# A change to a kernel

A Trainium2 kernel in raw Bass. Each change is traced through the code before it is run; then its result is given, and at the end why.

## The inputs

The reference program's inputs, by name, type and shape:

~~~text
x: float32 [32, 128, 128]
ctx_1024: float32 [32, 128, 128]
g_xattn: float32 [4]
g_ffn: float32 [4]
L0_xattn_Wq: float32 [128, 1024]
L0_xattn_bq: float32 [1024]
L0_xattn_Wk: float32 [128, 1024]
L0_xattn_bk: float32 [1024]
L0_xattn_Wv: float32 [128, 1024]
L0_xattn_bv: float32 [1024]
L0_xattn_Wo: float32 [1024, 128]
L0_xattn_bo: float32 [128]
L0_ffn_gate_w: float32 [8, 128]
L0_ffn_w1: float32 [8, 128, 128]
L0_ffn_b1: float32 [8, 128]
L0_ffn_w2: float32 [8, 128, 128]
L0_ffn_b2: float32 [8, 128]
L0_ffn_w3: float32 [8, 128, 128]
L0_ffn_b3: float32 [8, 128]
L0_ffn_sw1: float32 [256, 128]
L0_ffn_sw2: float32 [256, 128]
L0_ffn_sw3: float32 [128, 256]
L1_xattn_igate_kernel: float32 [384, 4]
L1_xattn_igate_bias: float32 [4]
L1_xattn_fgate_kernel: float32 [384, 4]
L1_xattn_fgate_bias: float32 [4]
L1_xattn_rms_scale: float32 [32]
L1_ffn_gate_w: float32 [8, 128]
L1_ffn_lb_bias: float32 [8]
L1_ffn_expert_gate_w: float32 [8, 64, 128]
L1_ffn_expert_up_w: float32 [8, 64, 128]
L1_ffn_expert_down_w: float32 [8, 128, 64]
L1_ffn_shared_gate_w: float32 [128, 128]
L1_ffn_shared_up_w: float32 [128, 128]
L1_ffn_shared_down_w: float32 [128, 128]
L2_xattn_ln_m_g: float32 [128]
L2_xattn_ln_m_b: float32 [128]
L2_xattn_ln_l_g: float32 [128]
L2_xattn_ln_l_b: float32 [128]
L2_xattn_Wq: float32 [128, 1024]
L2_xattn_Wkv: float32 [128, 2048]
L2_xattn_Wout: float32 [1024, 128]
L2_ffn_router_w: float32 [8, 128]
L2_ffn_router_b: float32 [8]
L2_ffn_fc1_w: float32 [8, 512, 128]
L2_ffn_fc1_b: float32 [8, 512]
L2_ffn_fc2_w: float32 [8, 128, 512]
L2_ffn_fc2_b: float32 [8, 128]
L2_ffn_layer_scale: float32 [8, 128]
L3_xattn_Wq: float32 [128, 128]
L3_xattn_Wk: float32 [128, 128]
L3_ffn_ln1_weight: float32 [128]
L3_ffn_ln1_bias: float32 [128]
L3_ffn_ln2_weight: float32 [128]
L3_ffn_ln2_bias: float32 [128]
L3_ffn_qkv_weight: float32 [192, 128]
L3_ffn_proj_weight: float32 [128, 128]
L3_ffn_router_weight: float32 [128, 8]
L3_ffn_moe_w1: float32 [8, 128, 256]
L3_ffn_moe_w2: float32 [8, 256, 128]
~~~

## The kernel

This version passes the check below. Parts that the changes do not touch are left out, as marked.

~~~python
from contextlib import ExitStack
import numpy as np
import concourse.bass as bass
from concourse import mybir
F32 = mybir.dt.float32
BF16 = mybir.dt.bfloat16
ALU = mybir.AluOpType
ACT = mybir.ActivationFunctionType
AX = mybir.AxisListType
ds = bass.ds
P = 128
NB = 32
D = 128
G4 = 4
NG = NB // G4
E = 8
BANK = 512
LN_EPS = 1e-5
class Chain:
    def __init__(self, eng, sem, base=0):
        self.eng, self.sem, self.base, self.n = eng, sem, base, 0
    def __call__(self, ins):
        ins.then_inc(self.sem, 1)
        self.n += 1
        self.eng.wait_ge(self.sem, self.base + self.n)
    def steps(self, n):
        assert self.n == n, (self.n, n)
def wait_apart(eng, sem):
    eng.sem_inc(sem, 1)
def per_row(ap, n):
    return ap.unsqueeze(2).to_broadcast([ap.shape[0], ap.shape[1], n])
def per_group(ap, n):
    return ap.unsqueeze(1).to_broadcast([ap.shape[0], n, ap.shape[1]])
# ... lines 34 to 36 left out
    def __init__(self, held):
        self.sems, self.held = [], held
class Space:
    def __init__(self, nc, ctx, name, k=None):
        self.nc, self.ctx, self.name = nc, ctx, name
        self.sem_ctx = ctx
        if k is not None:
            self.sem_ctx = k.finals.enter_context(ExitStack())
            k.stages.append(Stage(self.sem_ctx))
            self.stage = k.stages[-1]
    def sb(self, name, shape, dt=F32):
        return self.ctx.enter_context(self.nc.sbuf_tensor(f"{self.name}_{name}", shape, dt))
    def ps(self, name, shape, dt=F32):
        return self.ctx.enter_context(self.nc.psum_tensor(f"{self.name}_{name}_ps", shape, dt))
    def sem(self, name):
        sem = self.sem_ctx.enter_context(self.nc.semaphore(f"{self.name}_{name}"))
        if self.sem_ctx is not self.ctx:
            self.stage.sems.append(sem)
        return sem
# ... lines 56 to 60 left out
    last = k.stages[0].sems
    @block.sync
    def _(sp):
        for sem in last:
            sp.sem_clear(sem)
class Fetched:
    def __init__(self, s, k, name):
        k.fetches.append(self)
        self.arrived, self.loads, self.started = s.sem(f"{name}_weights"), [], False
# ... lines 70 to 74 left out
        for tile, src in self.loads:
            eng.dma_start(tile, src).then_inc(self.arrived, 16)
    def wait(self, eng):
        eng.wait_ge(self.arrived, 16 * len(self.loads))
class KeysAhead:
    def __init__(self, s, k, tiles, banks, slots):
        self.k, self.tiles, self.banks = k, tiles, banks
        self.kept = [s.sb(f"keys_kept{i}", [P, BANK]) for i in range(slots)]
        self.projected, self.taken = s.sem("keys_projected"), s.sem("keys_taken")
        self.stored = [s.sem(f"keys_stored{i}") for i in range(slots)]
# ... lines 85 to 110 left out
    def part(start, *shape, arena=arena):
        size = int(np.prod(shape))
        letters = "abc"[:len(shape)]
        flat = arena[:, start:start + size]
        if len(shape) == 1:
            return flat
        names = " ".join(letters)
        return flat.rearrange(f"p ({names}) -> p {names}", **dict(zip(letters, shape)))
# ... lines 119 to 125 left out
    f.w1, f.w2, f.w3 = (f.add(part(i * E * P, E, P, arena=arena2), d[f"L0_w{i + 1}T"]) for i in range(3))
    f.sw1, f.sw2, f.sw3 = (f.add(part((3 * E + 2 * i) * P, 2, P, arena=arena2), d[f"L0_sw{i + 1}T"]) for i in range(3))
    f.b1, f.b2, f.b3 = (f.add(s.sb(f"l0f_b{i}", [P, E])[:, :], d[f"L0_b{i}T"]) for i in (1, 2, 3))
# ... lines 129 to 139 left out
    f.w1, f.w2 = (f.add(part(E * D + i * E * 4 * P, E, 4, P), d[f"L2_w{i + 1}T"]) for i in range(2))
    f.scale_all = f.add(part(0, E, D), d["L2_ffn_layer_scale"].partition_broadcast(P))
    f.b1 = f.add(s.sb("l2f_b1", [P, E, 4])[:, :, :], d["L2_b1T"])
    f.scale8 = f.add(s.sb("l2f_scale8", [E, D])[:, :], d["L2_ffn_layer_scale"])
    f.bias8 = f.add(s.sb("l2f_bias8", [E, D])[:, :], d["L2_ffn_fc2_b"])
    f.router_bias = f.add(s.sb("l2f_router_bias", [P, E])[:, :], d["L2_ffn_router_b"].partition_broadcast(P))
# ... lines 146 to 153 left out
    f.w1, f.w2 = (f.add(part(E * D + i * E * 4 * P, E, 2, P), d[f"L3_w{i + 1}T"]) for i in range(2))
# ... lines 155 to 158 left out
    f.rows = f.add(part(0, NB, D), d["ctx"].rearrange("b p d -> p b d"))
def normalise(nc, k, name, source="x", twice=False, gain=None, shift=None, gate_w=None, logits=None, arriving=None,
              fetch=(), gains=None, attended=None):
    with ExitStack() as ctx:
        s = Space(nc, ctx, name, k)
        raw = {"x": k.x, "rows": k.rows}[source]
        stats = s.sb("stats", [P, NB, 6])
        mean, var, dif, rstd, rstd2, veps, veps2, shift_by = (s.sb(n, [P, NB]) for n in (
            "mean", "var", "dif", "rstd", "rstd2", "veps", "veps2", "shift_by"))
        halves = [slice(0, NB // 2), slice(NB // 2, NB)]
        powers = 2 if twice else 1
        scale = rstd2 if twice else rstd
# ... lines 171 to 175 left out
        BANKS = 4
        turned_ps = [s.ps(f"turned{i}", [P, BANK]) for i in range(BANKS)]
        logit_ps = [s.ps(f"logit{i}", [P, BANK]) for i in range(2)]
# ... lines 179 to 270 left out
                def route(g):
                    pe.wait_ge(evacuated, g + 1)
                    for t in range(g * G4, (g + 1) * G4):
                        at = t % (NB // 2)
                        ins = pe.matmul(logit_ps[t // (NB // 2)][:, at * E:(at + 1) * E], k.cols[:, t * P:(t + 1) * P],
                                        gate_w, start=True, stop=True)
                    ins.then_inc(logit_mm, 1)
# ... lines 278 to 346 left out
def normalise_measured(nc, k, name, twice=False, gain=None, shift=None, keep_rows=False, gate_w=None, columns=None,
# ... lines 348 to 350 left out
    with ExitStack() as ctx:
        s = Space(nc, ctx, name, k)
        mean, var, dif, scale, veps, shift_by = (s.sb(n, [P, NB]) for n in ("mean", "var", "dif", "scale", "veps", "shift_by"))
        parts = [slice(i, i + 2 * G4) for i in range(0, NB, 2 * G4)]
# ... lines 355 to 357 left out
        BANKS = 4
        WARM = 0 if gate_w is None else 24
        turned_ps = [s.ps(f"turned{i}", [P, BANK]) for i in range(BANKS)]
        logit_ps = [s.ps(f"logit{i}", [P, BANK]) for i in range(2)]
        warm_ps = s.ps("warm", [P, BANK])
        (chain, veps_ready, rstd_ready, scale_ready, normed, act_normed, turned, evacuated, logit_mm, logit_out) = (
            s.sem(n) for n in ("chain", "veps_ready", "rstd_ready", "scale_ready", "normed", "act_normed", "turned",
                               "evacuated", "logit_mm", "logit_out"))
# ... lines 366 to 418 left out
                def route(g):
                    pe.wait_ge(evacuated, g + 1)
                    for t in range(g * G4, (g + 1) * G4):
                        at = t % (NB // 2)
                        ins = pe.matmul(logit_ps[t // (NB // 2)][:, at * E:(at + 1) * E], columns[:, t * P:(t + 1) * P],
                                        gate_w, start=True, stop=True)
                    ins.then_inc(logit_mm, 1)
# ... lines 426 to 470 left out
def l0_attention(nc, k):
    H, DK = 16, 64
    C = H * DK // P
    SC = 1.0 / DK ** 0.5
    BODY, LAST_LAG = 2, 2
    LOOPS = (NB - 1 - LAST_LAG) // BODY
# ... lines 477 to 480 left out
        two = range(2)
# ... lines 482 to 490 left out
        score = [s.ps(f"score{i}", [P, BANK]) for i in range(4)]
# ... lines 492 to 502 left out
        def wait(eng, sem, q, per_tile, value):
            n = q * (BODY * per_tile) + value
            if not isinstance(q, int) or n >= 1:
                eng.wait_ge(sem, n)
        def schedule(eng, steps):
            def run(q, c):
                for step, behind in steps:
                    if not isinstance(q, int) or 0 <= q * BODY + c - behind < NB:
                        step(q, c - behind)
# ... lines 512 to 518 left out
        def tile(q, c):
            return (q * BODY + c) % NB
# ... lines 521 to 590 left out
                def exps(half):
                    def run(q, c):
                        for g in (2 * half, 2 * half + 1):
                            wait(act, nm_ready, q, 4, 4 * c + g + 1)
                            for h, chunk, i, p0 in heads(g):
                                act.activation(probs[c % 2][:, h, :], score[g][:, i * P:(i + 1) * P], ACT.Exp,
                                               bias=nm[:, h:h + 1], accum_out=sums[c % 2][:, h:h + 1]
                                               ).then_inc(probs_done, 1)
                    return run
                def take_output(half):
                    def run(q, c):
                        wait(act, av_mm, q, 2, 2 * c + half + 1)
                        act.activation(oT[:, 4 * half:4 * half + 4, :],
                                       av_ps[half][:, :].rearrange("p (c n) -> p c n", c=4), ACT.Copy).then_inc(o_ready, 1)
# ... lines 605 to 633 left out
                    def run(q, c):
                        for g in (2 * half, 2 * half + 1):
                            first = 8 * half + g % 2
                            wait(dve, s_mm, q, 4, 4 * c + g + 1)
                            dve.tensor_reduce(nm[:, first:first + 7:2], score[g][:, :].rearrange("p (h n) -> p h n", h=4),
                                              AX.X, ALU.max, negate=True).then_inc(nm_ready, 1)
                    return run
                def take_values(half):
                    def run(q, c):
                        wait(dve, v_mm, q, 2, 2 * c + half + 1)
                        dve.tensor_tensor(v[c % 2][:, 8 * half:8 * half + 8, :],
                                          proj[half][:, :].rearrange("p (h n) -> p h n", h=8),
                                          bv[:, half * BANK:(half + 1) * BANK].rearrange("p (h n) -> p h n", h=8),
                                          ALU.add).then_inc(v_out, 1)
# ... lines 648 to 671 left out
def top_two(link, dve, k, p, rest, eq, first, best, sel):
    for i, src in enumerate((p, rest)):
        link(dve.tensor_reduce(best[i][:, :], src[:, :, :], AX.X, ALU.max))
        link(dve.tensor_tensor(eq[:, :, :], src[:, :, :], per_row(best[i][:, :], E), ALU.is_equal))
        link(dve.tensor_tensor(eq[:, :, :], eq[:, :, :], per_group(k.rank[:, :], NB), ALU.mult))
        link(dve.tensor_reduce(first[:, :], eq[:, :, :], AX.X, ALU.max))
        link(dve.tensor_tensor(sel[i][:, :, :], eq[:, :, :], per_row(first[:, :], E), ALU.is_equal))
        if i == 0:
            link(dve.scalar_tensor_tensor(out=rest[:, :, :], in0=sel[0][:, :, :], scalar=-1e9, in1=p[:, :, :],
                                          op0=ALU.mult, op1=ALU.add))
# ... lines 682 to 684 left out
        p, work, eq, mask = (s.sb(n, [P, NB, E]) for n in ("p", "work", "eq", "mask"))
        sel = [s.sb(f"sel{i}", [P, NB, E]) for i in range(2)]
        best = [s.sb(f"best{i}", [P, NB]) for i in range(2)]
        red = s.sb("red", [P, NB])
        turned_ps = [s.ps(f"turned{i}", [P, BANK]) for i in range(8)]
        rows = s.sb("rows", [E, NB * P])
        chain, shifted, exped, mask_ready, turned, taken = (s.sem(n) for n in (
            "chain", "shifted", "exped", "mask_ready", "turned", "taken"))
# ... lines 693 to 736 left out
        w1, w2, w3, sw1, sw2, sw3, b1, b2, b3 = w.w1, w.w2, w.w3, w.sw1, w.sw2, w.sw3, w.b1, w.b2, w.b3
        two = range(2)
# ... lines 739 to 923 left out
def l1_gates(nc, k):
    NH = 4
    with ExitStack() as ctx:
# ... lines 927 to 935 left out
        stats = s.sb("stats", [P, NB, 6])
        mean, dif, var, rstd = (s.sb(n, [P, NB]) for n in ("mean", "dif", "var", "rstd"))
        STAGES, HALF = 4, NB // 2
        normed = [s.sb(f"normed{i}", [P, G4, D]) for i in range(STAGES)]
        turned_ps = ps[2:6]
        (measured, moments, mean_ready, var_ready, rstd_ready, rows_ready, rows_turned, cols_ready) = (s.sem(n) for n in (
            "measured", "moments", "mean_ready", "var_ready", "rstd_ready", "rows_ready", "rows_turned", "cols_ready"))
        (joined, loaded, gate_mm, gate_out, spread, chain, sized, softened, ready, turned, copied) = (
            s.sem(n) for n in ("joined", "loaded", "gate_mm", "gate_out", "spread", "chain", "sized", "softened", "ready",
                               "turned", "copied"))
# ... lines 946 to 994 left out
                def take_cols(g):
                    act.wait_ge(rows_turned, g + 1)
                    act.activation(k.ctx_normed[:, g * G4:(g + 1) * G4, :],
                                   turned_ps[g % STAGES][:, :].rearrange("p (t s) -> p t s", t=G4), ACT.Identity,
                                   scale=norms[:, 0:1], bias=norms[:, 1:2]).then_inc(cols_ready, 1)
# ... lines 1000 to 1068 left out
def l1_attention(nc, k):
    NH, HD = 4, 32
    SC = HD ** -0.5
    PAIRS = NB // 2
    with ExitStack() as ctx:
        s = Space(nc, ctx, "l1a", k)
        two = range(2)
        v_all = s.sb("v_all", [P, NB, NH, HD + 1])
        RING = 4
# ... lines 1078 to 1309 left out
def l1_route(nc, k):
    with ExitStack() as ctx:
        s = Space(nc, ctx, "l1r", k)
        rows = s.sb("rows", [E, NB * P])
        p, rest, eq, mask = (s.sb(n, [P, NB, E]) for n in ("p", "rest", "eq", "mask"))
        sel = [s.sb(f"sel{i}", [P, NB, E]) for i in range(2)]
        best = [s.sb(f"best{i}", [P, NB]) for i in range(2)]
        red = s.sb("red", [P, NB])
        part = s.sb("part", [P, 2, E])
        total = s.sb("total", [P, 2, E])
        TURNS = 6
        turned_ps = [s.ps(f"turned{i}", [P, BANK]) for i in range(TURNS)]
        sum_ps = s.ps("sum", [P, BANK])
        chain, biased, squashed, mask_ready, part_ready, turned, summed, used, act_used = (s.sem(n) for n in (
            "chain", "biased", "squashed", "mask_ready", "part_ready", "turned", "summed", "used", "act_used"))
# ... lines 1325 to 1383 left out
def l1_mixture(nc, k):
    PAIRS, NC, RING = E // 2, E // 2 + 1, 4
    with ExitStack() as ctx:
# ... lines 1387 to 1389 left out
        two = range(2)
        hidden = [s.sb(f"hidden{i}", [P, NC, BANK]) for i in two]
        chosen = [s.sb(f"chosen{i}", [P, BANK]) for i in range(RING)]
        gate = [s.sb(f"gate{i}", [P, BANK]) for i in range(3)]
        g_ps, u_ps, y_ps, keys_ps = ([s.ps(f"{n}{i}", [P, BANK]) for i in two] for n in ("g", "u", "y", "keys"))
        keys = KeysAhead(s, k, range(NB), keys_ps, 4)
# ... lines 1396 to 1398 left out
        with nc.Block() as block:
# ... lines 1400 to 1479 left out
            def _(dve):
# ... lines 1481 to 1485 left out
                def add(g):
# ... lines 1487 to 1491 left out
                    for t in range(g * G4, (g + 1) * G4):
                        dve.bn_stats(k.stats[:, t, :], k.x[:, t, :]).then_inc(k.measured, 1)
                for g in range(NG):
                    for c in range(NC):
# ... lines 1496 to 1504 left out
                                          ).then_inc(multiplied, 1)
# ... lines 1506 to 1519 stand in the diff
        w = k.l2w_w
# ... lines 1521 to 1524 left out
        probs = [[s.sb(f"probs{i}{a}", [P, Q4, KV]) for a in two] for i in two]
# ... lines 1526 to 1536 stand in the diff
             "v_ready", "x_done", "nm_ready", "probs_done", "inv_ready", "scaled", "t_ready", "o_ready"))
        def wait(eng, sem, q, per_round, value, most=None):
            n = q * int(BODY * per_round) + value
            if isinstance(q, int) and most is not None:
# ... lines 1541 to 1558 stand in the diff
            return lambda q, c: step(q, c, a)
        def tile(q, c):
            return (q + c // 2) % NB
        def own_of(q, c):
            return k.cols[:, ds(tile(q, c) * P, P)]
        with nc.Block() as block:
# ... lines 1565 to 1578 left out
            def _(pool):
                def scale(q, c, a):
                    wait(pool, inv_ready, q, 2, 2 * c + a + 1)
                    p = probs[c % 2][a]
                    pool.tensor_tensor(p[:, :, :], p[:, :, :],
                                       per_row(inv[c % 2][a][:, :, :].rearrange("p i o -> p (i o)"), KV), ALU.mult
                                       ).then_inc(scaled, 1)
                def place_tile(q, c):
# ... lines 1587 to 1593 stand in the diff
                def scores(q, c):
                    wait(pe, q_ready, q, 1, c + 1)
                    wait(pe, k_ready, q, 2, 2 * (c + 1))
                    wait(pe, k_loaded[c % 2], q, 8, 16 * (c // 2 + 1))
                    for a in two:
                        wait(pe, probs_done, q, H8, H8 * (c - 1) + 4 * (a + 1))
                        for i in two:
                            for odd in two:
                                rows = slice(DK * odd, DK * odd + DK)
# ... lines 1603 to 1606 left out
                def apply(q, c):
                    wait(pe, p0_ready, q, 2, 2 * (c + 1))
                    wait(pe, p1_ready, q, 2, 2 * (c + 1))
                    wait(pe, v_ready, q, 2, 2 * (c + 1))
# ... lines 1611 to 1620 left out
                def keys(q, c, a):
                    if a == 0:
# ... lines 1623 to 1628 stand in the diff
                                        start=True, stop=True)
                    ins.then_inc(k_mm, 1)
                def queries(q, c):
                    wait(pe, p1_ready, q, 2, 2 * (c - 2))
                    for i in range(4):
                        chunk = 4 * (c % 2) + i
# ... lines 1635 to 1637 left out
                def turn_probs(q, c, a):
                    wait(pe, scaled, q, 2, 2 * c + a + 1)
                    for j in two:
# ... lines 1641 to 1648 left out
                        for h in range(Q4):
                            ins = pe.transpose(side[j][:, h * P:(h + 1) * P], probs[c % 2][a][:, h, j * P:(j + 1) * P],
                                               k.ident[:, :])
                        ins.then_inc(p_mm, 1)
                def values(q, c, a):
                    if a == 0:
                        if last(q, c):
                            wait(pe, v_ready, q, 2, 2 * c)
                        else:
                            wait(pe, k_ready, q, 2, 2 * (c + 3))
                        wait(pe, t_ready, q, TILE, c // 2 + 1)
                    else:
                        wait(pe, v_ready, q, 2, 2 * c + 1)
# ... lines 1662 to 1664 left out
                def output(q, c):
                    wait(pe, o_ready, q, 1, c + 1)
                    wait(pe, p0_ready, q, 2, 2 * (c + 2), most=2 * ROUNDS)
                    if isinstance(q, int) and q * BODY + c == ROUNDS - 1:
                        wait(pe, x_done, q, 1, c)
                    for i in range(4):
# ... lines 1671 to 1677 stand in the diff
            def _(act):
                def exps(a, odd):
                    def run(q, c):
                        wait(act, nm_ready, q, 4, 4 * c + 2 * a + odd + 1)
                        wait(act, p_mm, q, 4, 4 * (c - 2) + 2 * (a + 1))
                        for i in two:
                            act.activation(probs[c % 2][a][:, 2 * i + odd, :], s_ps[a][odd][:, i * KV:(i + 1) * KV], ACT.Exp,
                                           bias=nm[c % 2][a][:, i, odd:odd + 1],
                                           accum_out=sums[c % 2][a][:, i, odd:odd + 1]).then_inc(probs_done, 1)
                    return run
                def take_keys(q, c, a):
                    wait(act, k_mm, q, 2, 2 * c + a + 1)
                    wait(act, s_mm, q, 4, 4 * (c - 2) + 2 * (a + 1))
                    act.activation(kT[c % 2][:, 1, 2 * a:2 * a + 2, :], side[2 * a][:, 0:2 * P].rearrange("p (i s) -> p i s", i=2),
                                   ACT.Copy).then_inc(k_ready, 1)
                def take_p(q, c, a):
# ... lines 1694 to 1697 left out
                def take_output(q, c):
                    wait(act, av_mm, q, 1, c + 1)
# ... lines 1700 to 1707 stand in the diff
                    for a in two:
                        for odd in two:
                            wait(dve, s_mm, q, 4, 4 * c + 2 * a + odd + 1)
                            dve.tensor_reduce(nm[c % 2][a][:, :, odd:odd + 1].rearrange("p i o -> p (i o)"),
                                              s_ps[a][odd][:, :].rearrange("p (i s) -> p i s", i=2),
                                              AX.X, ALU.max, negate=True).then_inc(nm_ready, 1)
                def take_queries(q, c):
# ... lines 1715 to 1718 left out
                def take_p(q, c, a):
# ... lines 1720 to 1723 left out
                def take_values(q, c, a):
                    wait(dve, v_mm, q, 2, 2 * c + a + 1)
                    wait(dve, av_mm, q, 1, c - 1)
                    dve.tensor_copy(v[c % 2][:, 1, Q4 * a:Q4 * a + Q4, :].rearrange("p h d -> p (h d)"), side[2][:, 0:Q4 * DK]
                                    ).then_inc(v_ready, 1)
                def invert(q, c, a):
                    wait(dve, probs_done, q, H8, H8 * c + 4 * (a + 1))
                    dve.reciprocal(inv[c % 2][a][:, :, :], sums[c % 2][a][:, :, :]).then_inc(inv_ready, 1)
                def add_output(q, c):
                    wait(dve, y_mm, q, 1, c + 1)
                    wait(dve, x_done, q, 1, c)
                    xt = k.x[:, ds(tile(q, c), 1), :].rearrange("p o d -> p (o d)")
                    dve.scalar_tensor_tensor(out=xt, in0=side[0][:, 0:D], scalar=k.tg[:, 2:3], in1=xt,
# ... lines 1737 to 1748 stand in the diff
        w1, w2 = w.w1, w.w2
# ... lines 1750 to 1752 left out
        p, rest, eq = (s.sb(n, [P, NB, E]) for n in ("p", "rest", "eq"))
        sel = [s.sb(f"sel{i}", [P, NB, E]) for i in range(2)]
        best = [s.sb(f"best{i}", [P, NB]) for i in range(2)]
        red = s.sb("red", [P, NB])
        queued = s.sb("queued", [P, NB, E])
        carry, total, until, place = (s.sb(n, [P, E, NB]) for n in ("carry", "total", "until", "place"))
# ... lines 1759 to 1761 left out
        (chain, filled, shifted, exped, queue_ready, counted, h_mm, act_done, o_mm, added, stored) = (s.sem(n) for n in (
# ... lines 1763 to 1882 left out
def l3_attention(nc, k):
    H, DA, ROUNDS = 16, 8, 4
    Q4, NQ = 4, 4
    SC = DA ** -0.5
    BODY = 4
    LAST_LAG = 3
    AHEAD = 4
    FIRST = BODY
    LOOPS = (NB - AHEAD - FIRST) // BODY
    GT = 2
    NGT, WIDE, GROUP = NB // GT, GT * P, 1 / GT
    CHUNKS, EX = 4, E // GT
    PARTS = 2
    ADDS = EX
    LOWEST = -3e38
    with ExitStack() as ctx:
# ... lines 1899 to 1905 stand in the diff
        qT, kT = s.sb("qT", [P, P]), [s.sb(f"kT{i}", [P, Q4, P]) for i in two]
        score = [s.sb(f"score{i}", [P, H, P]) for i in range(4)]
        work = s.sb("work", [P, H, P])
# ... lines 1909 to 1922 left out
        stats = s.sb("stats", [P, GT, 6])
        dif, both, spread, mean, rstd, shift = (s.sb(n, [P, GT]) for n in (
            "dif", "both", "spread", "mean", "rstd", "shift"))
        normed = s.sb("normed", [P, GT, D])
        def spare(tile, start, *shape):
            flat = tile[:, :, :].rearrange("p h s -> p (h s)")[:, start:start + int(np.prod(shape))]
            names = "abc"[:len(shape)]
# ... lines 1930 to 1941 stand in the diff
        s_ps = [s.ps(f"s{i}", [P, BANK]) for i in two]
# ... lines 1943 to 1947 left out
        (filled, v_ready, q_mm, q_ready, s_mm, s_ready, found, nm_ready, probs_done, compared,
# ... lines 1949 to 1956 stand in the diff
             "bias_mm", "bias_ready", "base_step", "measured", "norm_step", "norm_done", "turned", "cols_ready"))
        FINDS = (2 * ROUNDS - 1) * H
        BASE_STEPS, NORM_STEPS = 3, 10
        def wait(eng, sem, q, per_element, value):
            n = q * int(BODY * per_element) + value
            if not isinstance(q, int) or n >= 1:
                eng.wait_ge(sem, n)
        def schedule(eng, steps, loops=LOOPS, first=-AHEAD):
            def run(q, c):
                for step, behind in steps:
                    if not isinstance(q, int) or 0 <= q * BODY + c - behind < NB:
                        step(q, c - behind)
# ... lines 1969 to 1976 left out
        def tile(q, c):
            return (q * BODY + c) % NB
# ... lines 1979 to 1990 left out
        with nc.Block() as block:
# ... lines 1992 to 2100 left out
            def _(pe):
# ... lines 2102 to 2158 left out
                def bias_rows(q, g):
                    wait(pe, wT_ready, q, GROUP, g + 1)
                    wait(pe, cols_ready, q, GROUP, g)
# ... lines 2162 to 2165 left out
                def turn_rows(q, g):
# ... lines 2167 to 2170 left out
                    for j in range(GT):
                        ins = pe.transpose(misc_ps[:, j * P:(j + 1) * P], normed[:, j, :], k.ident[:, :])
# ... lines 2173 to 2180 stand in the diff
                output(0, 0, 1)
# ... lines 2182 to 2185 left out
                schedule(pe, [(for_part(output, 0), 1 - AHEAD), (for_part(hide, 0), -AHEAD), (for_part(hide, 1), -AHEAD),
# ... lines 2187 to 2193 left out
                              (for_part(apply, 2), 2), (for_part(turn_probs, 3), 2), (in_group(turn_weights, 0), -AHEAD),
                              (for_part(apply, 3), 2), (for_part(scores, 2), -1)], first=2 - AHEAD)
            @block.scalar
# ... lines 2197 to 2204 stand in the diff
                def take_p(q, c, n):
# ... lines 2206 to 2209 left out
                def take_y(q, u, x):
                    wait(act, o_mm, q, PARTS, PARTS * u + x + 1)
# ... lines 2212 to 2214 left out
                    for n in range(2 * GT):
                        e = expert(u, 2 * x + n // GT)
                        ins = act.activation(y[x][:, n, :], output_bank(u, x)[:, n * D:(n + 1) * D], ACT.Copy,
                                             scale=w_stage[u // GT % 2][:, n % GT, e:e + 1])
                    ins.then_inc(y_ready, 1)
                def exps(q, c, n):
                    if n == 0:
                        wait(act, nm_ready, q, 1, c + 1)
                        wait(act, p_mm, q, NQ, NQ * (c - 1))
                    for h in range(Q4 * n, Q4 * n + Q4):
                        ins = act.activation(probs[c % 2][:, h, :], score[c % 4][:, h, :], ACT.Exp,
                                             bias=nm[c % 2][:, h:h + 1]).then_inc(probs_done, 1)
# ... lines 2227 to 2281 left out
            def _(dve):
# ... lines 2283 to 2309 stand in the diff
                    return ps[:, :].rearrange("p (l e) -> p e l", e=E)
                link(dve.tensor_copy(total, by_expert(total_ps)))
# ... lines 2312 to 2316 left out
                for i in two:
                    kept = place[:, :, i * NB:(i + 1) * NB].rearrange("p e t -> p t e")
                    dve.tensor_tensor(sel[i], queued[:, i, :, :], kept, ALU.mult).then_inc(chain, 1)
                link.n += 2
                dve.wait_ge(chain, link.n)
                for i in two:
                    dve.tensor_tensor(sel[i], sel[i], per_row(best[i], E), ALU.mult).then_inc(chain, 1)
                link.n += 2
                dve.wait_ge(chain, link.n)
                link(dve.tensor_tensor(sel[0], sel[0], sel[1], ALU.add))
                dve.tensor_scalar(k.weight[:, :, :], sel[0], k.tg[:, 6:7], None, ALU.mult).then_inc(routed, 1)
# ... lines 2328 to 2363 left out
def l3_block_attention(nc, k):
    H, GK, R, HD, S, PJ = 16, 4, 4, 8, NB, 4
    SC = HD ** -0.5
    BODY = 4
# ... lines 2368 to 2371 left out
        two = range(2)
# ... lines 2373 to 2380 left out
        score = [s.sb(f"score{i}", [P, H, S]) for i in two]
# ... lines 2382 to 2400 left out
        def wait(eng, sem, q, per_n, value):
            n = q * (BODY * per_n) + value
            if not isinstance(q, int) or n >= 1:
                eng.wait_ge(sem, n)
        def schedule(eng, steps, between=None):
# ... lines 2406 to 2536 left out
                def exps(q, c):
                    wait(act, shifted, q, 1, c + 1)
                    act.activation(score[c % 2][:, :, :], score[c % 2][:, :, :], ACT.Exp).then_inc(exped, 1)
# ... lines 2540 to 2589 left out
def program(nc, d, out, first=0, last=99):
    with ExitStack() as ctx:
# ... lines 2592 to 2597 left out
        k.rows = s.sb("rows", [P, NB, D])
        k.cols = s.sb("cols", [P, NB * P])
        k.tg = s.sb("tg", [P, 8])
        k.ident, k.lower, k.upto, k.ones = (s.sb(n, [P, P]) for n in ("ident", "lower", "upto", "ones"))
        k.neg_half = s.sb("neg_half", [P, NB])
# ... lines 2603 to 2608 stand in the diff
        k.neg_top = nc.dram_tensor("neg_top", (P, P), F32, kind="Internal").ap()
        k.code_rows = nc.dram_tensor("code_rows", (E, NB * P), F32, kind="Internal").ap()
# ... lines 2611 to 2615 left out
        k.waited_pe, k.waited_pool, k.waited_dve = (s.sem(f"waited_{n}") for n in ("pe", "pool", "dve"))
        k.measured = s.sem("measured")
# ... lines 2618 to 2621 left out
        layers = [
            lambda: (normalise(nc, k, "n0a", arriving=k.x_in, fetch=(k.l0a_w, k.l0f_w, k.l1f_w, k.l1r_w, k.l2n_w, k.l3a_w, k.l3b_w)), l0_attention(nc, k)),
            lambda: (normalise_measured(nc, k, "n0f", fetch=(k.ctx_v_w,), keep_rows=True, gate_w=k.gates_w[:, 0, :], logits=k.logits),
                     l0_route(nc, k), l0_mixture(nc, k)),
            lambda: (normalise_measured(nc, k, "n1a", fetch=(k.ctx_cols_w, k.l2w_w)), l1_cross(nc, k)),
# ... lines 2627 to 2634 stand in the diff
            layer()
# ... lines 2636 to 2644 left out
def l3_block(nc, k):
    with ExitStack() as ctx:
# ... lines 2647 to 2651 left out
        normalise(nc, k, "n3m", attended=k.attended, gains=k.l3b_w, source="rows", gain=norms[:, 2:3], shift=norms[:, 3:4],
                  gate_w=k.gates_w[:, 3, :], logits=k.logits)
# ... lines 2654 to 2672 left out
        both = np.concatenate([a.pop(f"L1_ffn_expert_{n}_w").reshape(4, 128, 128),
                               a.pop(f"L1_ffn_shared_{n}_w")[None]])
# ... lines 2675 to 2716 left out
~~~

## The check

Each version is built for the chip and then run in the instruction-level simulator with its race detector on. The run must end, and the outputs must be finite and agree with the reference within bounds. A version can fail by a data race, a semaphore race, a deadlock, NaN or inf, wrong values, a read of memory that it has not written, or a refusal by the build. The simulator fills memory that was never written with NaN and refuses most reads of bytes that still belong to an earlier tile. The race detector takes semaphore waits and drains, with what follows from them, as order. Queue order serves between TensorE's matmuls and transposes, except in the row-tile case below; on another engine it does not order a compute instruction's write after an earlier compute instruction's read, whatever the distance. It also counts as data races, when nothing orders them, two engines on one PSUM bank and 32-partition quadrant, reads included; two matmuls from different row tiles of one tiling mode into one bank and quadrant; and two Pool instructions in which different Q7 cores both read or both write the same 16 partitions, the cores being counted from each operand's start partition. A wait on an engine's compute instruction covers its earlier compute instructions. Most reads of SBUF or PSUM bytes last written under another tensor's name are refused, padding included.

## Change 1, to the kernel above

~~~diff
--- before.py
+++ after.py
@@ -1506,14 +1506,71 @@
                         if c == 2 and g:
                             add(g - 1)
                 add(NG - 1)
+class Chooser:
+    TILES, PARTS = 8, 5
+    def __init__(self, s, k):
+        self.k = k
+        self.p, self.rest, self.eq = (s.sb(f"choose_{n}", [P, self.TILES, E]) for n in ("p", "rest", "eq"))
+        self.red = s.sb("choose_red", [P, self.TILES])
+        self.chain, self.shifted, self.exped = (s.sem(f"choose_{n}") for n in ("chain", "shifted", "exped"))
+        self.linked = None
+        self.turns = 0
+    def exps(self, act, chunk):
+        act.wait_ge(self.shifted, self.turns_of(chunk))
+        act.activation(self.p[:, :, :], self.p[:, :, :], ACT.Exp).then_inc(self.exped, 1)
+    def turns_of(self, chunk):
+        self.first = chunk if self.first is None else self.first
+        return chunk - self.first + 1
+    first = None
+    def choose(self, dve, chunk, part):
+        k, p, rest, eq, red = self.k, self.p, self.rest, self.eq, self.red
+        if self.linked is None:
+            self.linked = Chain(dve, self.chain)
+        link = self.linked
+        tiles = slice(self.TILES * chunk, self.TILES * (chunk + 1))
+        logits = k.logits[:, tiles, :]
+        sel = [k.picked[:, i, tiles, :] for i in range(2)]
+        best = [k.best[:, i, tiles] for i in range(2)]
+        chosen = rest[:, :, 0:2].rearrange("p t i -> p i t")
+        def pick(i, src):
+            link(dve.tensor_reduce(best[i], src[:, :, :], AX.X, ALU.max))
+            link(dve.tensor_tensor(eq[:, :, :], src[:, :, :], per_row(best[i], E), ALU.is_equal))
+            link(dve.tensor_tensor(eq[:, :, :], eq[:, :, :], per_group(k.rank[:, :], self.TILES), ALU.mult))
+            link(dve.tensor_reduce(red[:, :], eq[:, :, :], AX.X, ALU.max))
+            link(dve.tensor_tensor(sel[i], eq[:, :, :], per_row(red[:, :], E), ALU.is_equal))
+        if part == 0:
+            link(dve.tensor_reduce(red[:, :], logits, AX.X, ALU.max))
+            dve.tensor_tensor(p[:, :, :], logits, per_row(red[:, :], E), ALU.subtract).then_inc(self.shifted, 1)
+        elif part == 1:
+            return
+        elif part == 2:
+            dve.wait_ge(self.exped, self.turns_of(chunk))
+            link(dve.tensor_reduce(red[:, :], p[:, :, :], AX.X, ALU.add))
+            link(dve.reciprocal(red[:, :], red[:, :]))
+            link(dve.tensor_tensor(p[:, :, :], p[:, :, :], per_row(red[:, :], E), ALU.mult))
+            pick(0, p)
+        elif part == 3:
+            link(dve.scalar_tensor_tensor(out=rest[:, :, :], in0=sel[0], scalar=-1e9, in1=p[:, :, :],
+                                          op0=ALU.mult, op1=ALU.add))
+            pick(1, rest)
+        else:
+            link(dve.scalar_tensor_tensor(out=red[:, :], in0=best[0], scalar=1e-9, in1=best[1], op0=ALU.add, op1=ALU.add))
+            link(dve.reciprocal(red[:, :], red[:, :]))
+            for i in range(2):
+                link(dve.tensor_tensor(best[i], best[i], red[:, :], ALU.mult))
+            for i in range(2):
+                link(dve.tensor_scalar(chosen[:, i, :], best[i], 1e-9, None, ALU.is_gt))
+            for i in range(2):
+                link(dve.tensor_tensor(sel[i], sel[i], per_row(chosen[:, i, :], E), ALU.mult))
 def l2_attention(nc, k):
     H, DK, KV = 16, 64, 2 * P
     H8, Q4 = 8, 4
     SC = DK ** -0.5
     ROUNDS = NB * H // H8
-    BODY, FIRST, LAST_LAG = 2, 4, 2
+    BODY, FIRST, LAST_LAG = 2, 6, 6
     LOOPS = (ROUNDS - 1 - FIRST) // BODY
     TILE = 1 / BODY
+    CHUNKS = NB // Chooser.TILES - 1
     two = range(2)
     with ExitStack() as ctx:
         s = Space(nc, ctx, "l2a", k)
@@ -1526,11 +1583,19 @@
         pT = [[s.sb(f"pT{a}{j}", [P, Q4, P]) for j in two] for a in two]
         oT = s.sb("oT", [P, 4, P])
         own_t = s.sb("own_t", [P, P])
+        moments, mean_var, veps, rstd = (s.sb(n, [P, w]) for n, w in (("moments", 6), ("mean_var", 2), ("veps", 1), ("rstd", 1)))
+        normed, normed_cols = s.sb("normed", [P, D]), s.sb("normed_cols", [P, P])
+        chooser = Chooser(s, k)
         k_loaded, v_loaded = ([s.sem(f"{n}_loaded{i}") for i in two] for n in "kv")
         nm, sums, inv = ([[s.sb(f"{n}{i}{a}", [P, 2, 2]) for a in two] for i in two] for n in ("nm", "sums", "inv"))
         s_ps = [[s.ps(f"s{a}{odd}", [P, BANK]) for odd in two] for a in two]
         av_ps = s.ps("av", [P, BANK])
         side = [s.ps(f"side{i}", [P, BANK]) for i in range(3)]
+        turned_ps, logit_ps = side[2][:, 0:P], side[2][:, 0:E]
+        (moments_made, measured, veps_ready, rstd_ready, row_ready, turned, cols_ready, logit_mm, logit_ready, row_kept,
+         cols_kept) = (s.sem(n) for n in (
+             "moments_made", "measured", "veps_ready", "rstd_ready", "row_ready", "turned", "cols_ready", "logit_mm",
+             "logit_ready", "row_kept", "cols_kept"))
         (k_mm, q_mm, p_mm, v_mm, y_mm, s_mm, av_mm, k_ready, q_ready, p0_ready, p1_ready, v_ready, x_done,
          nm_ready, probs_done, inv_ready, scaled, t_ready, o_ready) = (s.sem(n) for n in (
              "k_mm", "q_mm", "p_mm", "v_mm", "y_mm", "s_mm", "av_mm", "k_ready", "q_ready", "p0_ready", "p1_ready",
@@ -1541,18 +1606,31 @@
                 n = min(n, most)
             if not isinstance(q, int) or n >= 1:
                 eng.wait_ge(sem, n)
-        def schedule(eng, steps):
+        def schedule(eng, steps, beside=None, parts=0):
             def run(q, c):
                 for step, behind in steps:
                     if not isinstance(q, int) or 0 <= q * BODY + c - behind < ROUNDS:
                         step(q, c - behind)
+            def loop(first, last):
+                with eng.Fori(first, last) as q:
+                    for c in range(FIRST, FIRST + BODY):
+                        run(q, c)
             for c in range(-2, FIRST):
                 run(0, c)
-            with eng.Fori(0, LOOPS) as q:
-                for c in range(FIRST, FIRST + BODY):
-                    run(q, c)
-            for c in range(FIRST, ROUNDS + LAST_LAG - LOOPS * BODY):
-                run(LOOPS, c)
+            done = 0
+            for chunk in range(CHUNKS if beside else 0):
+                until = Chooser.TILES * (chunk + 1)
+                loop(done, until)
+                for part in range(parts):
+                    beside(chunk, part)
+                    for c in range(FIRST, FIRST + BODY):
+                        run(until + part, c)
+                done = until + parts
+            if done < LOOPS:
+                loop(done, LOOPS)
+            done = max(done, LOOPS)
+            for c in range(FIRST, ROUNDS + LAST_LAG - done * BODY):
+                run(done, c)
         def last(q, c):
             return isinstance(q, int) and q * BODY + c + 2 >= ROUNDS
         def part(step, a):
@@ -1587,7 +1665,27 @@
                     if c % 2 == 0:
                         wait(pool, v_mm, q, 2, 2 * c)
                         pool.tensor_copy(own_t[:, :], own_of(q, c)).then_inc(t_ready, 1)
-                schedule(pool, [(place_tile, 1), (part(scale, 0), 0), (part(scale, 1), 0)])
+                def inverse_std(q, c):
+                    if c % 2:
+                        t = c // 2
+                        wait(pool, measured, q, TILE, t + 1)
+                        wait(pool, row_ready, q, TILE, t)
+                        wait_apart(pool, k.waited_pool)
+                        pool.tensor_scalar(veps[:, :], mean_var[:, 1:2], LN_EPS, None, ALU.add).then_inc(veps_ready, 1)
+                        wait(pool, veps_ready, q, TILE, t + 1)
+                        pool.tensor_tensor(rstd[:, :], veps[:, :], k.neg_half[:, 0:1], ALU.pow).then_inc(rstd_ready, 1)
+                def keep_row(q, c):
+                    if c % 2:
+                        t = c // 2
+                        wait(pool, row_ready, q, TILE, t + 1)
+                        pool.tensor_copy(k.rows[:, ds(tile(q, c), 1), :].rearrange("p o d -> p (o d)"), normed[:, :]
+                                         ).then_inc(row_kept, 1)
+                def keep_cols(q, c):
+                    if c % 2:
+                        wait(pool, cols_ready, q, TILE, c // 2 + 1)
+                        pool.tensor_copy(own_of(q, c), normed_cols[:, :]).then_inc(cols_kept, 1)
+                schedule(pool, [(place_tile, 1), (part(scale, 0), 0), (part(scale, 1), 0), (inverse_std, 2), (keep_row, 5), (keep_cols, 6)])
+                pool.wait_ge(cols_kept, NB)
             @block.tensor
             def _(pe):
                 w.wait(pe)
@@ -1623,6 +1721,10 @@
                         wait(pe, x_done, q, 1, c - 3)
                     else:
                         wait(pe, v_ready, q, 2, 2 * (c - 2))
+                        if c % 2:
+                            wait(pe, cols_ready, q, TILE, (c - 7) // 2 + 1)
+                        else:
+                            wait(pe, logit_ready, q, TILE, (c - 8) // 2 + 1)
                     for i in two:
                         chunk = 4 * (c % 2) + 2 * a + i
                         ins = pe.matmul(side[2 * a][:, i * P:(i + 1) * P], wk[:, chunk * P:(chunk + 1) * P], own_of(q, c),
@@ -1671,7 +1773,20 @@
                         ins = pe.matmul(side[0][:, 0:D], oT[:, i, :], wo[:, 4 * (c % 2) + i, :], start=(i == 0),
                                         stop=(i == 3))
                     ins.then_inc(y_mm, 1)
-                schedule(pe, [(scores, 0), (apply, 2), (part(keys, 0), -1), (queries, -1), (part(keys, 1), -1),
+                def turn_row(q, c):
+                    if c % 2:
+                        t = c // 2
+                        wait(pe, row_ready, q, TILE, t + 1)
+                        wait(pe, v_ready, q, 2, 2 * (c + 4), most=2 * ROUNDS)
+                        wait(pe, logit_ready, q, TILE, t)
+                        pe.transpose(turned_ps, normed[:, :], k.ident[:, :]).then_inc(turned, 1)
+                def route(q, c):
+                    if c % 2:
+                        t = c // 2
+                        wait(pe, cols_ready, q, TILE, t + 1)
+                        wait(pe, v_ready, q, 2, 2 * (c + 5), most=2 * ROUNDS)
+                        pe.matmul(logit_ps, normed_cols[:, :], k.gates_w[:, 2, :], start=True, stop=True).then_inc(logit_mm, 1)
+                schedule(pe, [(scores, 0), (turn_row, 5), (route, 6), (apply, 2), (part(keys, 0), -1), (queries, -1), (part(keys, 1), -1),
                               (part(turn_probs, 0), 1), (part(values, 0), 1), (part(turn_probs, 1), 1),
                               (part(values, 1), 1), (output, 2)])
             @block.scalar
@@ -1700,8 +1815,19 @@
                     wait(act, y_mm, q, 1, c)
                     act.activation(oT[:, :, :], av_ps[:, :].rearrange("p (i s) -> p i s", i=4), ACT.Copy
                                    ).then_inc(o_ready, 1)
-                schedule(act, [(exps(0, 0), 0), (exps(0, 1), 0), (take_output, 2), (part(take_keys, 0), -1), (exps(1, 0), 0),
-                               (part(take_keys, 1), -1), (part(take_p, 0), 1), (exps(1, 1), 0), (part(take_p, 1), 1)])
+                def take_cols(q, c):
+                    if c % 2:
+                        t = c // 2
+                        wait(act, turned, q, TILE, t + 1)
+                        wait(act, logit_mm, q, TILE, t)
+                        wait(act, cols_kept, q, TILE, t)
+                        act.activation(normed_cols[:, :], turned_ps, ACT.Copy).then_inc(cols_ready, 1)
+                def choose(chunk, part):
+                    if part == 1:
+                        chooser.exps(act, chunk)
+                schedule(act, [(exps(0, 0), 0), (exps(0, 1), 0), (take_cols, 5), (take_output, 2), (part(take_keys, 0), -1),
+                               (exps(1, 0), 0), (part(take_keys, 1), -1), (part(take_p, 0), 1), (exps(1, 1), 0),
+                               (part(take_p, 1), 1)], choose, Chooser.PARTS)
             @block.vector
             def _(dve):
                 def maxima(q, c):
@@ -1737,12 +1863,39 @@
                                              op0=ALU.mult, op1=ALU.add).then_inc(x_done, 1)
                 def measure(q, c):
                     if c % 2:
+                        t = c // 2
                         wait(dve, x_done, q, 1, c + 1)
-                        dve.bn_stats(k.stats[:, ds(tile(q, c), 1), :].rearrange("p o s -> p (o s)"),
-                                     k.x[:, ds(tile(q, c), 1), :].rearrange("p o d -> p (o d)")).then_inc(k.measured, 1)
-                schedule(dve, [(maxima, 0), (take_queries, -1), (part(invert, 0), 0), (part(take_p, 0), 1),
+                        wait_apart(dve, k.waited_dve)
+                        dve.bn_stats(moments[:, :], k.x[:, ds(tile(q, c), 1), :].rearrange("p o d -> p (o d)")
+                                     ).then_inc(moments_made, 1)
+                        wait(dve, moments_made, q, TILE, t + 1)
+                        wait(dve, row_ready, q, TILE, t)
+                        wait_apart(dve, k.waited_dve)
+                        dve.bn_aggr(mean_var[:, :], moments[:, :]).then_inc(measured, 1)
+                def norm_row(q, c):
+                    if c % 2:
+                        t = c // 2
+                        wait(dve, rstd_ready, q, TILE, t + 1)
+                        wait(dve, turned, q, TILE, t)
+                        wait(dve, row_kept, q, TILE, t)
+                        dve.tensor_scalar(normed[:, :], k.x[:, ds(tile(q, c), 1), :].rearrange("p o d -> p (o d)"),
+                                          mean_var[:, 0:1], rstd[:, :], ALU.subtract, ALU.mult).then_inc(row_ready, 1)
+                def take_logits(q, c):
+                    if c % 2:
+                        wait(dve, logit_mm, q, TILE, c // 2 + 1)
+                        dve.tensor_tensor(k.logits[:, ds(tile(q, c), 1), :].rearrange("p o e -> p (o e)"), logit_ps,
+                                          router_bias, ALU.add).then_inc(logit_ready, 1)
+                def choose(chunk, part):
+                    if part == 0:
+                        dve.wait_ge(logit_ready, Chooser.TILES * (chunk + 1))
+                    chooser.choose(dve, chunk, part)
+                router_bias = k.l2f_w.router_bias
+                k.l2f_w.wait(dve)
+                schedule(dve, [(maxima, 0), (take_logits, 6), (take_queries, -1), (norm_row, 4), (part(invert, 0), 0), (part(take_p, 0), 1),
                                (part(take_values, 0), 1), (part(take_p, 1), 1), (part(take_values, 1), 1),
-                               (part(invert, 1), 0), (add_output, 2), (measure, 2)])
+                               (part(invert, 1), 0), (add_output, 2), (measure, 2)],
+                         choose, Chooser.PARTS)
+                dve.wait_ge(logit_ready, NB)
 def last_mixture(nc, k, name, gate, capacity, w):
     with ExitStack() as ctx:
         s = Space(nc, ctx, name, k)
@@ -1899,7 +2052,7 @@
         s = Space(nc, ctx, "l3a", k)
         w, wf = k.l3a_w, k.l2f_w
         wq = w.wq
-        w1, w2, b1, bias8, router_bias = wf.w1, wf.w2, wf.b1, wf.bias8, wf.router_bias
+        w1, w2, b1, bias8 = wf.w1, wf.w2, wf.b1, wf.bias8
         two = range(2)
         v_raw = [s.sb(f"v_raw{i}", [P, D]) for i in two]
         v = [s.sb(f"v{i}", [P, H, DA + 1]) for i in range(4)]
@@ -1930,12 +2083,11 @@
             return flat if len(shape) == 1 else flat.rearrange(f"p ({' '.join(names)}) -> p {' '.join(names)}",
                                                                **dict(zip(names, shape)))
         NE, LQ = NB * E, 2 * NB
-        p, rest, eq = (spare(score[3], i * NE, NB, E) for i in range(3))
         sel = [spare(score[3], (3 + i) * NE, NB, E) for i in two]
-        best = [spare(score[3], 5 * NE + i * NB, NB) for i in two]
-        red = spare(score[3], 5 * NE + 2 * NB, NB)
-        queued, carry, total, until = (spare(work, 2 * i * NE, *shape) for i, shape in enumerate((
-            (2, NB, E), (E, LQ), (E, LQ), (E, LQ))))
+        queued, best = k.picked, [k.best[:, i, :] for i in two]
+        carry, total, until = (spare(work, 2 * i * NE, E, LQ) for i in range(3))
+        chooser = Chooser(s, k)
+        LAST_CHUNK = NB // Chooser.TILES - 1
         place = spare(score[2], 0, E, LQ)
         capacity = int(1.2 * (NB * P // E + 1))
         ov_ps, p_ps, o2_ps, misc_ps = (s.ps(n, [P, BANK]) for n in ("o", "p", "l2o", "misc"))
@@ -1949,8 +2101,8 @@
          masked, p_mm, p_ready, av_mm, inv_ready, o_ready, x_done) = (s.sem(n) for n in (
              "filled", "v_ready", "q_mm", "q_ready", "s_mm", "s_ready", "found", "nm_ready",
              "probs_done", "compared", "masked", "p_mm", "p_ready", "av_mm", "inv_ready", "o_ready", "x_done"))
-        (chain, carry_made, shifted, exped, queue_ready, counted, routed) = (s.sem(n) for n in (
-            "chain", "carry_made", "shifted", "exped", "queue_ready", "counted", "routed"))
+        (chain, carry_made, queue_ready, counted, routed) = (s.sem(n) for n in (
+            "chain", "carry_made", "queue_ready", "counted", "routed"))
         (summed, h_mm, act_done, o_mm, y_ready, x_added, w_staged, wT_mm, wT_ready, bias_mm, bias_ready,
          base_step, measured, norm_step, norm_done, turned, cols_ready) = (s.sem(n) for n in (
              "summed", "h_mm", "act_done", "o_mm", "y_ready", "x_added", "w_staged", "wT_mm", "wT_ready",
@@ -2173,8 +2325,8 @@
                     ins.then_inc(turned, 1)
                 for at in range(2 * EX):
                     hide(0, 0, at)
-                pe.wait_ge(queue_ready, 2)
-                flat = queued.rearrange("p i t e -> p (i t e)")
+                pe.wait_ge(queue_ready, 1)
+                flat = queued[:, :, :, :].rearrange("p i t e -> p (i t e)")
                 pe.matmul(prefix_ps[:, :], k.upto[:, :], flat, start=True, stop=True).then_inc(counted, 1)
                 pe.matmul(total_ps[:, :], k.ones[:, :], flat, start=True, stop=True).then_inc(counted, 1)
                 output(0, 0, 0)
@@ -2197,8 +2349,7 @@
             def _(act):
                 w.wait(act)
                 wf.wait(act)
-                act.wait_ge(shifted, 1)
-                act.activation(p, p, ACT.Exp).then_inc(exped, 1)
+                chooser.exps(act, LAST_CHUNK)
                 def take_cols(q, g):
                     wait(act, turned, q, GROUP, g + 1)
                     act.activation(k.cols[:, ds(first_tile(q, g) * P, WIDE)], misc_ps[:, 0:WIDE], ACT.Copy).then_inc(cols_ready, 1)
@@ -2283,27 +2434,9 @@
                 w.wait(dve)
                 wf.wait(dve)
                 link = Chain(dve, chain)
-                link(dve.tensor_tensor(k.logits[:, :, :], k.logits[:, :, :], per_group(router_bias, NB), ALU.add))
-                link(dve.tensor_reduce(red, k.logits[:, :, :], AX.X, ALU.max))
-                dve.tensor_tensor(p, k.logits[:, :, :], per_row(red, E), ALU.subtract).then_inc(shifted, 1)
-                dve.wait_ge(exped, 1)
-                link(dve.tensor_reduce(red, p, AX.X, ALU.add))
-                link(dve.reciprocal(red, red))
-                link(dve.tensor_tensor(p, p, per_row(red, E), ALU.mult))
-                top_two(link, dve, k, p, rest, eq, red, best, sel)
-                link(dve.scalar_tensor_tensor(out=red, in0=best[0], scalar=1e-9, in1=best[1], op0=ALU.add, op1=ALU.add))
-                link(dve.reciprocal(red, red))
-                chosen = rest[:, :, 0:2].rearrange("p t i -> p i t")
-                for i in two:
-                    dve.tensor_tensor(best[i], best[i], red, ALU.mult).then_inc(chain, 1)
-                link.n += 2
-                dve.wait_ge(chain, link.n)
-                for i in two:
-                    dve.tensor_scalar(chosen[:, i, :], best[i], 1e-9, None, ALU.is_gt).then_inc(chain, 1)
-                link.n += 2
-                dve.wait_ge(chain, link.n)
-                for i in two:
-                    dve.tensor_tensor(queued[:, i, :, :], sel[i], per_row(chosen[:, i, :], E), ALU.mult).then_inc(queue_ready, 1)
+                for part in range(Chooser.PARTS):
+                    chooser.choose(dve, LAST_CHUNK, part)
+                dve.sem_inc(queue_ready, 1)
                 dve.wait_ge(counted, 2)
                 dve.wait_ge(carry_made, 2)
                 def by_expert(ps):
@@ -2603,6 +2736,7 @@
         k.rank = s.sb("rank", [P, E])
         k.gates_w = s.sb("gates_w", [P, 4, E])
         k.logits, k.weight = (s.sb(n, [P, NB, E]) for n in ("logits", "weight"))
+        k.picked, k.best = s.sb("picked", [P, 2, NB, E]), s.sb("best", [P, 2, NB])
         k.stats = k.logits[:, :, 0:6]
         k.aT, k.emT = s.sb("aT", [P, P]), s.sb("emT", [P, P])
         k.expert_weight = s.sb("expert_weight", [P, E])
@@ -2627,8 +2761,7 @@
             lambda: (normalise_measured(nc, k, "n1f", fetch=(k.l2f_w,), gate_w=k.gates_w[:, 1, :], logits=k.logits),
                      l1_route(nc, k), l1_mixture(nc, k)),
             lambda: l2_cross(nc, k),
-            lambda: (normalise_measured(nc, k, "n2f", keep_rows=True, gate_w=k.gates_w[:, 2, :], logits=k.logits),
-                     l3_attention(nc, k)),
+            lambda: l3_attention(nc, k),
             lambda: l3_block(nc, k),
         ]
         for layer in layers[first:last]:
~~~

### Trace

1. The hunks, in order.
   - New `Chooser`: SBUF `p/rest/eq/red`, semaphores `chain/shifted/exped`; it writes `k.picked` and `k.best`.
   - `l2_attention`: `FIRST, LAST_LAG` go 4, 2 to 6, 6; `CHUNKS` is added.
   - New tiles `moments, mean_var, veps, rstd, normed, normed_cols`, eleven semaphores, and `turned_ps`, `logit_ps` as views of PSUM `side[2]`.
   - `schedule` gains `beside`/`parts`.
   - Pool: `inverse_std`, `keep_row`, `keep_cols`.
   - PE: two waits in `keys`, new `turn_row` (lag 5) and `route` (lag 6).
   - Act: `take_cols` (lag 5) and `choose`.
   - DVE: `measure` rewritten, `norm_row` (4), `take_logits` (6), `choose`.
   - `l3_attention`: routing goes through `Chooser`, with `queued = k.picked` and `queue_ready` at 1.
   - `program`: two new tiles, and the `normalise_measured` call "n2f" is removed.

2. Loop bounds. ROUNDS = 32*16/8 = 64, LOOPS = (64-1-6)//2 = 28, CHUNKS = 3. With `beside`: loop 0..8, parts at q = 8..12, done 13; loop 13..16, parts 16..20, done 21; loop 21..24, parts 24..28, done 29. Then `done < LOOPS` is false, and `range(6, 70-58)` gives steps 64..69. Part q = 28 covers steps 62, 63. Without `beside`: loop to 28, then c = 6..13 at q = 28, steps 62..69. Both cover every step once.

3. Does the chooser see its logits? `take_logits` for tile t (round 2t+1) runs at step 2t+7. After q = 0..7 the last step is 21, so t = 7 is done, and `logit_ready` is 8 = `8*(chunk+1)`. `turns_of` is first called by Act with chunk 0, giving 1, 2, 3; in l3 `first` is 3 and gives 1. Act issues the Exp at part 1, DVE waits `exped` at part 2. `chosen` lies in `rest`, last read before by `pick(1, rest)`, whose links are waited. This closes.

4. The row chain for tile t. `bn_stats` then `moments_made` t+1 waited, then `bn_aggr` raises `measured`; Pool waits it, makes `veps`, waits it, makes `rstd`. `norm_row` waits `rstd_ready` t+1, `turned` t and `row_kept` t before it rewrites `normed`. `bn_aggr` waits `row_ready` t before rewriting `mean_var`. `take_cols` waits `logit_mm` t and `cols_kept` t before rewriting `normed_cols`. Each new tile is written before its first read. Pool's operands are SBUF only.

5. Does `keep_cols` overwrite `k.cols` that `place_tile` or PE still reads? Tile t is read by keys, queries and `place_tile` for rounds 2t, 2t+1. PE waits `t_ready` in `values` a = 0 long before the transpose of that row, and `cols_ready` follows the transpose. Ordered.

6. `side[2]`, middle trip. PE order in step s: scores(s), turn_row(s-5), route(s-6), apply(s-2), keys0(s+1), queries, keys1(s+1), turn_probs0(s-1), values0(s-1), turn_probs1, values1, output(s-2). At s = 20: turn_row round 15, t = 7, waits `v_ready` 2*(15+4) = 38, which is values(18) taken, the last occupant; `logit_ready` 7 covers route round 13 at step 19. Then keys1(21), c odd, waits `cols_ready` (21-7)//2+1 = 8, the evacuation of this very transpose. At s = 21: route round 15 waits `cols_ready` 8 and `v_ready` 40; keys1(22) waits `logit_ready` (22-8)//2+1 = 8. The middle is closed by the two waits added in `keys`.

7. `side[2]`, last trips. The guard against `keys` or `values` overwriting logits or the turned row sits in `keys` with a = 1, at round s+1. At s = 63 that is round 64, which `schedule` drops. Does another line guard? At step 63 route(57) (t = 28) writes `side[2][:, 0:8]`. DVE reads it in take_logits(57), raising `logit_ready` to 29. The next PE write of `side[2]` is values(62, 0). Here q = 28, an int, and 62+2 >= 64, so `last` is true and the wait is `wait(pe, v_ready, q, 2, 2 * c)` = 124, plus `t_ready` 32.

8. Does `v_ready` 124 imply take_logits(57)? It is raised by take_values(61, 1), at DVE step 62; take_logits(57) is in DVE step 63. It does not. Other PE waits between: apply(61) needs `p0_ready`, `p1_ready`, `v_ready` at 124, all from step 62. turn_probs(62, 0) needs `scaled` 125, following invert(62, 0) in DVE step 62. Lines 1641 to 1648 are left out, but as unchanged lines they cannot name `logit_ready`. An unchanged wait could help only if it reached something DVE does in step 63 after take_logits: take_p(62) needs `p_mm` of this same turn_probs(62), and invert(63) feeds round 63 only; take_queries(64) does not exist. add_output(61) needs output(61), issued later. So nothing visible reaches it.

9. The same at s = 64: turn_row(59) writes `turned_ps`, Act's take_cols(59) reads it in its step 64, and keys(65) does not exist. values(63, 0) waits `v_ready` 126 (DVE step 63) and writes `side[2]`. apply(62) and turn_probs(63, 0) wait on work of step 63 or on `scaled` 127, from invert(63) in step 63. Act's step 64 take_cols is not among these. `cols_ready` 30 is first waited by route at step 65. So the read of the turned row and the matmul write are unordered too.

10. Do later steps repeat it? From s = 65 no values remain, and turn_row/route alternate with waits `logit_ready` t and `cols_ready` t+1. Clean. Two spots remain, on one bank and all four quadrants; the Trainium skill on PSUM counts a TensorE write against a VectorE or ScalarE read there as a collision even without shared bytes.

11. `l3_attention`: `dve.sem_inc(queue_ready, 1)` follows linked ops whose completion DVE has waited, and PE waits 1. `k.picked` for chunks 0..2 was written in the previous layer by DVE with waits. The router bias is now added in `take_logits`, after `k.l2f_w.wait(dve)`. This part holds.

12. Weighing: the loop body is guarded, but the guard hangs on `keys` of the next round, and the tail has none while `values` still runs twice. The forecast is an unordered PE write against DVE's logits read at step 63, and against Act's read at step 64. The remaining doubt is the left-out lines of `turn_probs`.

Verdict before the run: it fails with a data race (chance of passing: 14 in 100).

### Result

The version failed with a data race.

~~~text
PsumBankConflict: PSUM bank conflict (core 0): PE WRITE(l2a_side2_ps) and the earlier DVE READ(l2a_side2_ps) both use PSUM bank 7, partitions 0-31, and nothing orders them: the earlier instruction is DVE instruction #2148 and engine PE is only synchronized with DVE instructions through #2143.
Prior Instruction I-12988 : DVE TensorTensor wait:S[l2a_logit_mm]>=29 out=[dt.float32@net_logits_set+224:[[256, 128], [1, 8]]] in=[dt.float32@l2a_side2_ps_set:[[512, 128], [1, 8]], dt.float32@net_l2f_router_bias_set:[[8, 128], [1, 8]]] op=AluOpType.add  update:S[l2a_logit_ready]++1
Current Instruction I-9464 :  PE Matmult wait:S[l2a_t_ready]>=32 out=[dt.float32@l2a_side2_ps_set:[[512, 128], [1, 256]]] in=[dt.float32@net_arena2_set+2048:[[4096, 128], [1, 256]], dt.float32@l2a_own_t_set:[[128, 128], [1, 128]]] start_tensor_calc=True stop_tensor_calc=True tile_size=(128, 128) tile_position=(0, 0)  update:S[l2a_v_mm]++1
~~~

## Trying a fix

Steps 7 and 8 found this fault: the DVE read waiting `l2a_logit_mm` >= 29 is `take_logits` of round 57, and the PE matmul waiting `l2a_t_ready` >= 32 is `values(62, 0)`. Step 9 names its twin in `values(63, 0)`; both are mended.

~~~diff
--- before.py
+++ after.py
@@ -1757,4 +1757,8 @@
                         if last(q, c):
                             wait(pe, v_ready, q, 2, 2 * c)
+                            if c % 2:
+                                wait(pe, cols_ready, q, TILE, (c - 5) // 2 + 1)
+                            else:
+                                wait(pe, logit_ready, q, TILE, (c - 6) // 2 + 1)
                         else:
                             wait(pe, k_ready, q, 2, 2 * (c + 3))
~~~

With `q` = 28, round 62 waits `logit_ready` 29 and round 63 waits `cols_ready` 30, the counts the dropped `keys` calls would have asked for. Their sources, `route(57)` and `turn_row(59)`, are issued earlier in the same PE steps, and neither reader needs the `values` it now holds back, so no deadlock is expected. No memory is added. The main risk is a second fault in `l3_attention` or in left-out lines, hidden by the first. Chance of passing: 83 in 100.

The patched version passed the check.

The run confirms that the two waits together leave no fault the check reports; the patched version was not run on a chip. No run tried either wait alone, so the need for the `cols_ready` wait rests on the printed code, with lines 1641 to 1648 of `turn_probs` left out. The patch cures the fault and keeps the whole change. It gives up only the overlap of the `values` writes of rounds 62 and 63 with the reads of `side[2]`.

## Why change 1 failed

The deciding rule is the check's: two engines on one PSUM bank and quadrant need an order. The Trainium skill's PSUM page states the same for the chip. Before the change, `side[2]` held neither the turned row nor the logits in this block, so the `v_ready` wait in `values` had no such read to cover.

A chip would be exposed when timing overlaps: a collision is error 1004 with wrong data, and the write also covers the logits' columns 0 to 7.

The trace in hindsight. Steps 7, 8 and 9 hold, and steps 7 and 8 decided the case. Step 8, and the doubt in step 12, rested partly on the left-out lines of `turn_probs`; the result settles that nothing there orders the pair. The second fault, in step 9, was not shown by a run of its own, as the message names only the first pair. By the printed code it stands in the failing version, though the message does not show that the left-out lines of `turn_probs` leave this second pair unordered. The patched version orders the pair with the `cols_ready` 30 wait in any case.

To carry over. When a PSUM bank shared in a software pipeline is guarded by a wait in the next round's step, check the tail, where that step is dropped while another user of the bank still runs, and trace each remaining wait to the step that raises it.
